# A change to a kernel

A Trainium2 kernel in raw Bass. Each change is traced through the code before it is run; then its result is given, and at the end why.

## The inputs

The reference program's inputs, by name, type and shape:

~~~text
x: float32 [6250, 256]
src: int32 [100000]
dst: int32 [100000]
edge_attr_64: float32 [100000, 64]
edge_weight: float32 [100000]
L0_gnn_ln_g: float32 [256]
L0_gnn_ln_b: float32 [256]
L0_gnn_Wq: float32 [256, 256]
L0_gnn_bq: float32 [256]
L0_gnn_Wk: float32 [256, 256]
L0_gnn_bk: float32 [256]
L0_gnn_Wv: float32 [256, 256]
L0_gnn_bv: float32 [256]
L0_gnn_Wo: float32 [256, 256]
L0_gnn_bo: float32 [256]
L0_gnn_Wdk: float32 [256, 64]
L0_gnn_bdk: float32 [256]
L0_gnn_Wdv: float32 [256, 64]
L0_gnn_bdv: float32 [256]
L0_ffn_Wr: float32 [256, 8]
L0_ffn_br: float32 [8]
L0_ffn_ln_g: float32 [8, 256]
L0_ffn_ln_b: float32 [8, 256]
L0_ffn_W1: float32 [8, 256, 1024]
L0_ffn_b1: float32 [8, 1024]
L0_ffn_W2: float32 [8, 1024, 256]
L0_ffn_b2: float32 [8, 256]
~~~

## The kernel

This version passes the check below. Parts that the changes do not touch are left out, as marked.

~~~python
import math
from contextlib import ExitStack
import concourse.bass as bass
from concourse import mybir
P = 128
N = 6250
E = 100000
D = 256
R = 64
NE = 8
HID = 1024
DC = D // P
KC = HID // P
NT = -(-N // P)
ET = -(-E // P)
EPS = 1e-5
CUT = 5.0
U = 12
PAIRS = U // 2
ITEMS_IT = 2 * U
CH = 120
HALVES_CH = CH // U
# ... lines 23 to 32 left out
FULL = ET // P
REST = ET - FULL * P
G256 = 2 * P
SGS = (2 * NT * P + NE * G256) // G256
# ... lines 37 to 41 left out
I32 = mybir.dt.int32
# ... lines 43 to 47 left out
def ds(start, size):
    return bass.ds(start, size)
# ... lines 50 to 75 left out
def slot_free(eng, sem, n, per=1):
# ... lines 77 to 80 left out
        self.eng, self.sem, self.n = eng, sem, 0
# ... lines 82 to 85 left out
def build_program(nc, a, out):
    ctx = ExitStack()
    with ctx:
        def dram(name, shape, dt=F32):
# ... lines 90 to 101 stand in the diff
            return in_use[-1]
# ... lines 103 to 106 left out
        def outer(name, shape, dt=F32):
            return ctx.enter_context(nc.sbuf_tensor(name, shape, dt))
# ... lines 109 to 114 stand in the diff
        ln_s = outer("ln_s", [P, 8, NT])
        slot_i = outer("slot_i", [P, NT, 2], I32)
        w_top = outer("w_top", [P, NT, 2])
# ... lines 118 to 120 left out
        agg = agg_room.enter_context(nc.sbuf_tensor("agg", [P, NT * D], F32))[:, :]
        with ExitStack() as first_room:
# ... lines 123 to 129 stand in the diff
            junk = first("junk", [P, ET])
        q_hi = q_room.enter_context(nc.sbuf_tensor("q_hi", [P, NT * D], F32R, side="right"))[:, :]
        q_lo = q_room.enter_context(nc.sbuf_tensor("q_lo", [P, NT * D], F32R, side="right"))[:, :]
# ... lines 133 to 163 left out
        with ExitStack() as s1:
            def sb(name, shape, dt=F32):
                return s1.enter_context(nc.sbuf_tensor(name, shape, dt))
            def ps(name, shape):
                return s1.enter_context(nc.psum_tensor(name, shape, F32))
            def sem(name):
                return named(name)
            xt = agg.rearrange("p (t d) -> p t d", d=D)
            wqkv = sb("wqkv", [P, DC, 3 * D])
            g_col = sb("g_col", [P, DC])
            b_col = sb("b_col", [P, DC])
            b_rep = sb("b_rep", [P, DC, P])
            bias_in = sb("bias_in", [1, 3 * D])
            bias_all = sb("bias_all", [P, 3 * D])
            normed = sb("normed", [P, 2, D])
            wqkv_hi = sb("wqkv_hi", [P, DC, 3 * D], F32R)
            wqkv_lo = sb("wqkv_lo", [P, DC, 3 * D], F32R)
# ... lines 181 to 186 left out
            block_f = sb("block_f", [P, 2, FULL + 1])
# ... lines 188 to 198 left out
            last_col = sb("last_col", [P, 1])
# ... lines 200 to 205 stand in the diff
            ew_g = sb("ew_g", [P, P])
            ew_turn = sb("ew_turn", [P, P])
            ew_whole = sb("ew_whole", [P, P], I32)
            half_pi = sb("half_pi", [P, 1])
            metas = sb("metas", [P, 3, P])
            rel_b = sb("rel_b", [P, P], BF16)
            meta_out = sb("meta_out", [P, HALVES_CH, 3, U])
            tp = ps("tp", [P, 2, 512])
            proj = ps("proj", [P, 2, 1024])
            meta_ps = ps("meta_ps", [P, 512])
            s_x = [sem(f"s_x{k}") for k in range(7)]
            s_w = sem("s_w")
            s_bin = sem("s_bin")
            s_const = sem("s_const")
# ... lines 220 to 224 left out
            s_fold = sem("s_fold")
            s_bias_mm = sem("s_bias_mm")
            s_bias = sem("s_bias")
# ... lines 228 to 238 left out
            gate = sem("gate1")
            s_res = sem("s_res")
# ... lines 241 to 253 stand in the diff
            sin_made = sem("sin_made")
# ... lines 255 to 260 stand in the diff
            block = s1.enter_context(nc.Block())
            def more_chunks(eng):
                return eng.value_load(n_run[0:1, 1:2], min_val=CH_IN + 1, max_val=MAX_CH)
            G = NT // 7
            x_rows = a["x"].rearrange("(t p) d -> p t d", p=P)
            @block.sync
            def _(sp):
                sp.sem_inc(chunk_stored, 64)
# ... lines 269 to 300 stand in the diff
                sp.sem_inc(gate_sp1, 1)
            @block.gpsimd
            def _(pool):
                c = Chain(pool, s_const)
                c(pool.memset(ones[:, :], 1.0))
                c(pool.affine_select(out=ident[:, :], in_=ones[:, :], compare_op=ALU.is_equal, fill=0.0, base=0,
                                     pattern=[[-1, P]], channel_multiplier=1))
                c(pool.iota(iota_free[:, :], pattern=[[1, P]], base=0, channel_multiplier=0,
# ... lines 309 to 314 stand in the diff
                          allow_small_or_imprecise_dtypes=True).then_inc(s_iota, 1)
# ... lines 316 to 331 left out
                def between(k, u):
                    if u == 0 and not (isinstance(k, int) and k == CH_IN):
                        gather_chunk(k)
                over_tiles_and_chunks(pool, split_q, between)
# ... lines 336 to 353 stand in the diff
                    slot_free(act, transposed[s], n)
                    act.sem_inc(gate, 1)
                    act.activation(normed[:, s, :], agg[:, ds(t * D, D)], ACT.Identity, scale=rstd2[:, ds(t, 1)],
                                   bias=bias_s[:, ds(t, 1)]).then_inc(normed_made[s], 1)
                    act.activation(agg[:, ds(t * D, D)], agg[:, ds(t * D, D)], ACT.Identity,
                                   scale=tmp_a[:, ds(t, 1)], bias=bias_r[:, ds(t, 1)]).then_inc(res_made, 1)
                def round_turned(s, n):
                    slot_free(act, projected[s], n)
                    act.sem_inc(gate, 1)
                    act.wait_ge(transposed[s], n + 1)
                    act.sem_inc(gate, 1)
                    act.activation(turned_hi[:, s, :], tp[:, s, 0:D], ACT.Copy).then_inc(rounded[s], 1)
# ... lines 366 to 371 left out
                def store_res(t):
                    act.wait_ge(res_made, t + 1)
                    act.sem_inc(gate, 1)
                    act.dma_start(res_table[ds(t * P, P), :], agg[:, ds(t * D, D)]).then_inc(s_res, 16)
                def turn_weights(k):
                    act.wait_ge(turn_ready, k + 1)
                    act.sem_inc(gate, 1)
                    act.activation(ew_turn[0:CH, :], ew_turn[0:CH, :], ACT.Sin, scale=-2.0 * math.pi,
                                   bias=half_pi[0:CH, 0:1]).then_inc(sin_made, 1)
                def between(c, u):
                    if u == 2 and not (isinstance(c, int) and c == 0):
                        turn_weights(c - 1)
# ... lines 384 to 393 stand in the diff
                def tile_ranges():
# ... lines 395 to 398 left out
                    for k, op in ((0, ALU.min), (1, ALU.max)):
                        c(dve.tensor_reduce(least[:, k, 0:FULL], dst_rows[:, 0:FULL, :], AX, op))
                        c(dve.tensor_reduce(least[0:REST, k, FULL:FULL + 1], dst_rows[0:REST, FULL, :], AX, op))
                    c(dve.tensor_copy(block_i[:, :, :], least[:, :, :]))
                    c(dve.tensor_scalar(block_i[:, :, :], block_i[:, :, :], 7, None, ALU.arith_shift_right))
# ... lines 404 to 415 stand in the diff
                    c(dve.scalar_tensor_tensor(out=junk[:, :], in0=iota_row[:, :], scalar=-float(ET),
                                               in1=meets[:, :], op0=ALU.add, op1=ALU.mult))
                    c(dve.tensor_reduce(of_block[:, 1:2], junk[:, :], AX, ALU.min))
                    c(dve.tensor_scalar(of_block[:, 1:2], of_block[:, 1:2], float(ET), None, ALU.add))
                    c(dve.tensor_tensor(of_block[:, 0:1], of_block[:, 2:3], of_block[:, 1:2], ALU.subtract))
                    c(dve.tensor_scalar(pairs_i[:, :], of_block[:, 0:1], 0.0, 1.0, ALU.max, ALU.add))
                    c(dve.tensor_scalar(pairs_i[:, :], pairs_i[:, :], 1, None, ALU.arith_shift_right))
                    c(dve.tensor_scalar(of_block[:, 0:1], pairs_i[:, :], 2.0, None, ALU.mult))
                    c(dve.tensor_scalar(of_block[:, 2:3], of_block[:, 2:3], -1.0, None, ALU.add))
                    for m in range(3):
                        c(dve.tensor_scalar(spread[:, m, :], ident[:, :], of_block[:, m:m + 1], None, ALU.mult))
                    dve.sem_inc(s_spread, 1)
                def item_counts():
                    dve.wait_ge(s_by_block, 1)
                    c(dve.tensor_copy(by_block[:, :, :].rearrange("p m b -> p (m b)"), meta_ps[:, 0:3 * P]))
                    c(dve.tensor_tensor_scan(upto[:, :], ones[:, 0:NT], by_block[:, 0, 0:NT], 0.0, ALU.mult, ALU.add))
                    c(dve.tensor_tensor(offset[:, :], by_block[:, 1, 0:NT], upto[:, :], ALU.subtract))
                    c(dve.tensor_tensor(offset[:, :], offset[:, :], by_block[:, 0, 0:NT], ALU.add))
                    c(dve.tensor_scalar(count[:, 0:1], upto[:, NT - 1:NT], 1.0 / CH, None, ALU.mult))
                    c(dve.tensor_scalar(junk[:, 0:MAX_CH], iota_row[:, 0:MAX_CH], count[:, 0:1], None, ALU.is_lt,
                                        ALU.add, accum_out=n_f[:, 1:2]))
                    c(dve.tensor_scalar(n_f[:, 0:1], n_f[:, 1:2], -1.0, -float(CH), ALU.add, ALU.mult))
                    c(dve.tensor_tensor(count[:, 0:1], upto[:, NT - 1:NT], n_f[:, 0:1], ALU.add))
                    c(dve.tensor_scalar(count[:, 0:1], count[:, 0:1], 1.0 / ITEMS_IT, None, ALU.mult))
                    c(dve.tensor_scalar(junk[:, 0:CH // ITEMS_IT], iota_row[:, 0:CH // ITEMS_IT], count[:, 0:1], None,
                                        ALU.is_lt, ALU.add, accum_out=n_f[:, 0:1]))
                    c(dve.tensor_scalar(count[:, 0:1], n_f[:, 1:2], -1.0, float(CH // ITEMS_IT), ALU.add, ALU.mult))
                    c(dve.tensor_tensor(n_f[:, 0:1], n_f[:, 0:1], count[:, 0:1], ALU.add))
                    c(dve.tensor_scalar(n_f[:, 0:1], n_f[:, 0:1], -1.0, None, ALU.add))
# ... lines 445 to 478 stand in the diff
                    dve.wait_ge(rounded[s], n + 1)
                    dve.tensor_tensor(turned_lo[:, s, :], tp[:, s, 0:D], turned_hi[:, s, :].bitcast(F32),
                                      ALU.subtract).then_inc(copied[s], 1)
                def evacuate(t, s, n, last):
# ... lines 483 to 486 left out
                    dve.tensor_tensor(kv_out[:, s, :], proj[:, s, 0:2 * D], bias_all[:, 0:2 * D], ALU.add) \
                        .then_inc(evacuated[s], 1)
# ... lines 489 to 495 stand in the diff
                        nonlocal done
                        done += 1
                        ins.then_inc(s_link, 1)
                        dve.wait_ge(s_link, so_far + done)
                    return link
# ... lines 501 to 511 left out
                def place_tiles(link):
# ... lines 513 to 515 left out
                    dve.tensor_copy(tab_i[:, 0:1], tile_col[:, :]).then_inc(tiles_known, 1)
# ... lines 517 to 520 left out
                def prepare(k, link):
# ... lines 522 to 525 left out
                    dve.scalar_tensor_tensor(out=ew_turn[0:CH, :], in0=ew_turn[0:CH, :], scalar=-1.0,
                                             in1=ew_turn[0:CH, :], op0=ALU.mult, op1=ALU.max).then_inc(turn_ready, 1)
                    dve.tensor_copy(metas[0:CH, 0, :], src_g[0:CH, :]).then_inc(metas_made, 1)
# ... lines 529 to 532 left out
                def cut_off(k, link):
                    dve.wait_ge(sin_made, k + 1)
# ... lines 535 to 544 stand in the diff
                    dve.tensor_copy(meta_out[:, :, 0, :].bitcast(I32), turned[0])
                    for m in range(1, 3):
                        ins = dve.tensor_copy(meta_out[:, :, m, :], turned[m])
                    ins.then_inc(meta_copied, 1)
                link = None
                def between(k, u):
                    nonlocal link
# ... lines 552 to 564 stand in the diff
                    elif u == 5 and more:
# ... lines 566 to 568 left out
                with dve.Fori(CH_IN, more_chunks(dve)) as k:
                    link = linker(LINKS * k)
# ... lines 571 to 592 stand in the diff
                    slot_free(pe, copied[s], n)
                    pe.wait_ge(normed_made[s], n + 1)
                    for k in range(DC):
                        mm = pe.transpose(tp[:, s, k * P:(k + 1) * P], normed[:, s, k * P:(k + 1) * P], ident[:, :])
                    mm.then_inc(transposed[s], 1)
                def products(t, s, n, last):
# ... lines 599 to 604 left out
                    for lo, hi in ((0, 512), (512, 3 * D)):
                        for i, (x, w, k) in enumerate(parts):
                            mm = pe.matmul(proj[:, s, lo:hi], x[:, s, k * P:(k + 1) * P], w[:, k, lo:hi],
# ... lines 608 to 614 stand in the diff
                def between(k, u):
                    if u == 4 and not (isinstance(k, int) and k == 0):
# ... lines 617 to 623 left out
        with ExitStack() as s3:
            def sb(name, shape, dt=F32):
                return s3.enter_context(nc.sbuf_tensor(name, shape, dt))
            def ps(name, shape):
                return s3.enter_context(nc.psum_tensor(name, shape, F32))
# ... lines 629 to 637 stand in the diff
            part_sel = sb("part_sel", [P, 2])
# ... lines 639 to 649 left out
            onehot = sb("onehot", [P, 3, 2, P])
# ... lines 651 to 657 stand in the diff
            s_wd = sem("s_wd")
# ... lines 659 to 665 stand in the diff
            rel_landed = [sem(f"rel_landed{g}") for g in range(GROUPS)]
# ... lines 667 to 669 left out
            gate_pool = sem("gate_pool3")
# ... lines 671 to 714 left out
            def _(sp):
                sp.dma_start(w_in, a["wd_t"]).then_inc(s_wd, 16)
                sp.wait_ge(s_blank, 2)
                for r in (0, R):
                    sp.dma_start(b_in[r:r + 2, :], a["bd"]).then_inc(s_wd, 16)
                    sp.dma_start(part_sel[r:r + 2, :], a["part_sel"]).then_inc(s_wd, 16)
                def half_step(h, half):
# ... lines 722 to 730 left out
                    for p in range(PAIRS):
                        if p % 2 == 0:
                            group_done(sp, turned, half - 1, p // 2)
                            sp.dma_start(rel_in[:, p // 2, :],
                                         rel_rows[ds(half * U + 2 * p, 4), :].rearrange("u e -> (u e)")
                                         .unsqueeze(0).to_broadcast([P, 4 * P])).then_inc(rel_landed[p // 2], 16)
# ... lines 737 to 746 left out
                    sp.dma_start(meta_in[:, h, :, :].rearrange("p k u -> p (k u)"),
                                 meta_cols[ds(half, 1), :, U:3 * U].rearrange("a p m -> (a p) m")) \
                        .then_inc(meta_landed[h], 16)
# ... lines 750 to 758 stand in the diff
                    two = slice(2 * g, 2 * g + 2)
                    pool.tensor_tensor(ea_lo[:, two, :], ea_in[:, two, :], ea_hi[:, two, :].bitcast(F32),
                                       ALU.subtract).then_inc(ea_split[g], 1)
                def half_step(h, half):
# ... lines 763 to 768 stand in the diff
                            pool.indirect_dma_start(kv_in[:, u, :], None, kv_table,
                                                    bass.IndirectOffsetOnAxis(ap=src_i[:, h, u:u + 1], axis=0)) \
# ... lines 771 to 775 left out
            def _(act):
# ... lines 777 to 783 stand in the diff
# ... lines 784 to 788 left out
                def one_hots_t(half, g):
# ... lines 790 to 793 left out
                    act.activation(distance, rel_in[:, g, :], ACT.Abs, bias=neg_part[:, 0:1]).then_inc(turned[g], 1)
# ... lines 795 to 798 left out
                    act.activation(onehot_t[:, g, :], distance, ACT.Relu, bias=1.0,
                                   scale=-1.0).then_inc(onehot_t_made[g], 1)
# ... lines 801 to 827 left out
            def _(pe):
                pe.wait_ge(s_w_parts, 4)
# ... lines 830 to 945 left out
        with ExitStack() as s4:
            def sb(name, shape, dt=F32):
                return s4.enter_context(nc.sbuf_tensor(name, shape, dt))
            def ps(name, shape):
                return s4.enter_context(nc.psum_tensor(name, shape, F32))
# ... lines 951 to 1043 left out
            def sb(name, shape, dt=F32):
                return s5.enter_context(nc.sbuf_tensor(name, shape, dt))
# ... lines 1046 to 1054 left out
            rows = sb("rows", [P, NT])
            numbers = sb("numbers", [P, SGS + 1])
# ... lines 1057 to 1222 left out
        def late(name, shape, dt=F32):
            return raw_room.enter_context(nc.sbuf_tensor(name, shape, dt))
# ... lines 1225 to 1227 left out
        gains = late("gains", [P, NE * DC])
# ... lines 1229 to 1238 left out
        with ExitStack() as s6:
# ... lines 1240 to 1250 left out
            G = NT // 7
            @block.sync
            def _(sp):
                for tile, name in ((gains[:, :], "ffn_g"), (offs[:, :], "ffn_b"), (b1_cols[:, :], "b1")):
                    sp.dma_start(tile, a[name]).then_inc(small_landed, 16)
                sp.dma_start(b2_rows[:, :], a["b2"].to_broadcast([P, NE * D])).then_inc(small_landed, 16)
                for e in range(2):
                    if e:
# ... lines 1259 to 1265 stand in the diff
                sp.wait_ge(out_set, 16 * 7)
# ... lines 1267 to 1298 left out
        with ExitStack() as s7:
            def sb(name, shape, dt=F32):
                return s7.enter_context(nc.sbuf_tensor(name, shape, dt))
            def ps(name, shape):
                return s7.enter_context(nc.psum_tensor(name, shape, F32))
# ... lines 1304 to 1307 left out
            live = sb("live", [P, 2])
# ... lines 1309 to 1318 stand in the diff
            warm = sb("warm", [P, 1])
            xt_ps = ps("xt_ps", [P, DC, G256])
            h_ps = ps("h_ps", [P, KC, G256])
# ... lines 1322 to 1328 left out
            x_rounded = named("x_rounded")
# ... lines 1330 to 1333 left out
            h_split = named("h_split")
# ... lines 1335 to 1341 stand in the diff
            gate7p, gate7a, gate7w = named("gate7p"), named("gate7a"), named("gate7w")
# ... lines 1343 to 1349 left out
            def _(pool):
# ... lines 1351 to 1353 left out
                def split(e, s):
# ... lines 1355 to 1357 left out
                    for m, (hi, lo) in enumerate(flat_parts(s)):
                        pool.tensor_copy(hi, raw[m][:, :]).then_inc(weights_split, 1)
# ... lines 1360 to 1362 left out
                def scatter(e):
                    with pool.Fori(bound(e + 1), bound(e + 2)) as g:
# ... lines 1365 to 1372 stand in the diff
# ... lines 1373 to 1380 left out
            def _(sp):
# ... lines 1382 to 1395 left out
                sp.wait_ge(xs_landed, 16 * n + 32)
# ... lines 1397 to 1406 stand in the diff
                def turn(g):
                    pe.wait_ge(xs_landed, 16 * g + 16)
                    for k in range(2):
                        for c in range(DC):
                            mm = pe.transpose(xt_ps[:, c, k * P:(k + 1) * P], xs[:, k, c * P:(c + 1) * P], ident[:, :])
                    mm.then_inc(x_turned, 1)
                def layer1(g, s):
                    pe.wait_ge(x_split, g + 1)
                    for j in range(KC):
# ... lines 1416 to 1419 left out
                        for i, (w, x, c) in enumerate(parts):
                            mm = pe.matmul(h_ps[:, j, :], w[:, c, j * P:(j + 1) * P], x[:, c, :],
                                           start=(i == 0), stop=(i == len(parts) - 1))
                        if j % 2:
                            mm.then_inc(h_made, 1)
                def layer2(g, s):
                    pe.wait_ge(y_taken, g + 1)
                    for j in range(KC):
# ... lines 1428 to 1430 left out
                        for k in range(2):
                            for i, (x, w) in enumerate(parts):
                                mm = pe.matmul(y_ps[:, k, 0:D], x[:, j, k * P:(k + 1) * P], w[:, j, :],
                                               start=(j == 0 and i == 0), stop=(j == KC - 1 and i == 2))
                    mm.then_inc(y_made, 1)
                turn(0)
                with pe.Fori(0, NE // 2) as pair:
                    for s in range(2):
# ... lines 1439 to 1441 left out
                        first = pe.value_load(bounds[0:1, ds(e + 1, 1)], min_val=0, max_val=SGS)
# ... lines 1443 to 1447 left out
            def _(act):
# ... lines 1449 to 1455 stand in the diff
                with act.Fori(0, n) as g:
# ... lines 1457 to 1459 left out
                    for b in range(BANKS):
# ... lines 1461 to 1471 stand in the diff
            def _(dve):
                dve.sem_inc(y_taken, 1)
                links = Chain(dve, s_link7)
                LINKS = 6
                def take_tags():
                    dve.tensor_copy(raw_tags[:, :, :], xs[:, :, D:XW]).then_inc(tags_taken, 1)
                for k in range(2):
                    links(dve.tensor_scalar(dump[:, k:k + 1], iota_part[:, :], float(DUMP + k * P), None, ALU.add))
                def read_tags(link, e):
                    link(dve.tensor_copy(gate_of[:, :].unsqueeze(2), raw_tags[:, :, ds(e, 1)]))
                    link(dve.tensor_tensor(row_of[:, :], raw_tags[:, :, NE], dump[:, :], ALU.subtract))
# ... lines 1483 to 1493 stand in the diff
                take_tags()
# ... lines 1495 to 1498 left out
                def group(g):
                    following = expert(dve, g + 1)
                    done = 0
                    def link(ins):
                        nonlocal done
                        done += 1
                        ins.then_inc(s_link7, 1)
                        dve.wait_ge(s_link7, g * LINKS + (links.n + done))
# ... lines 1507 to 1518 stand in the diff
                                      b2_rows[:, ds(e * D, D)].unsqueeze(1).to_broadcast([P, 2, D]), ALU.add) \
# ... lines 1520 to 1539 left out
    def padded(v, rows, fill=0):
# ... lines 1541 to 1578 left out
~~~

## The check

Each version is built for the chip and then run in the instruction-level simulator with its race detector on. The run must end, and the outputs must be finite and agree with the reference within bounds. A version can fail by a data race, a semaphore race, a deadlock, NaN or inf, wrong values, a read of memory that it has not written, or a refusal by the build. The simulator fills memory that was never written with NaN and refuses most reads of bytes that still belong to an earlier tile. The race detector takes semaphore waits and drains, with what follows from them, as order. Queue order serves between TensorE's matmuls and transposes, except in the row-tile case below; on another engine it does not order a compute instruction's write after an earlier compute instruction's read, whatever the distance. It also counts as data races, when nothing orders them, two engines on one PSUM bank and 32-partition quadrant, reads included; two matmuls from different row tiles of one tiling mode into one bank and quadrant; and two Pool instructions in which different Q7 cores both read or both write the same 16 partitions, the cores being counted from each operand's start partition. A wait on an engine's compute instruction covers its earlier compute instructions. Most reads of SBUF or PSUM bytes last written under another tensor's name are refused, padding included.

## Change 1, to the kernel above

~~~diff
--- before.py
+++ after.py
@@ -90,12 +90,10 @@
             return nc.dram_tensor(name, shape, dt, kind="Internal").ap()
         kv_table = dram("kv_table", [NT * P, 2 * D])
         res_table = dram("res_table", [NT * P, D])
-        range_rows = dram("range_rows", [2, (FULL + 1) * P])
         meta_cols = dram("meta_cols", [MAX_ITEMS // U, P, 3 * U])
         rel_rows = dram("rel_rows", [MAX_ITEMS, P], BF16)
         item_tab = dram("item_tab", [2, MAX_ITEMS], I32)
         slot_x = dram("slot_x", [(SGS + 2) * G256, XW])
-        acc = dram("acc", [NT * P + 2 * P, D])
         in_use = []
         def named(name):
             in_use.append(nc.alloc_semaphore(name))
@@ -109,6 +107,7 @@
         ident = outer("ident", [P, P])
         iota_free = outer("iota_free", [P, P])
         iota_part = outer("iota_part", [P, 1])
+        neg_part = outer("neg_part", [P, 1])
         ones = outer("ones", [P, P])
         n_run = outer("n_run", [P, 2], I32)
         stats = outer("stats", [P, NT, 6])
@@ -123,7 +122,6 @@
             def first(name, shape, dt=F32):
                 return first_room.enter_context(nc.sbuf_tensor(name, shape, dt, side="right"))
             dst_rows = first("dst_rows", [P, FULL + 1, P], I32)
-            ranges = first("ranges", [P, 2, ET])
             meets = first("meets", [P, ET])
             spread = first("spread", [P, 3, P])
             iota_row = first("iota_row", [P, ET])
@@ -200,6 +198,7 @@
             void_col = sb("void_col", [P, 1])
             base_col = sb("base_col", [P, 1])
             tab_i = sb("tab_i", [P, 2], I32)
+            tab_kept = sb("tab_kept", [P, 2], I32)
             tab_out = sb("tab_out", [P, 2], I32)
             src_g = sb("src_g", [P, P], I32)
             dst_g = sb("dst_g", [P, P], I32)
@@ -241,13 +240,14 @@
             s_dst = sem("s_dst")
             s_c2 = sem("s_c2")
             s_blocks = sem("s_blocks")
-            s_rng_st = sem("s_rng_st")
+            s_meets = sem("s_meets")
             s_rng = sem("s_rng")
             s_iota = sem("s_iota")
             s_spread = sem("s_spread")
             s_by_block = sem("s_by_block")
             s_count = sem("s_count")
             s_link = sem("s_link")
+            agg_blank = sem("agg_blank")
             tiles_known = sem("tiles_known")
             gathered = sem("gathered")
             turn_ready = sem("turn_ready")
@@ -255,6 +255,7 @@
             metas_made = sem("metas_made")
             metas_turned = sem("metas_turned")
             meta_copied = sem("meta_copied")
+            tiles_given = sem("tiles_given")
             chunk_stored = sem("chunk_stored")
             gate_p = sem("gate_p1")
             gate_sp1 = sem("gate_sp1")
@@ -269,32 +270,38 @@
                 sp.dma_start(dst_rows[:, 0:FULL, :],
                              a["dst"][0:FULL * P, :].rearrange("(c p) e -> p c e", p=P)).then_inc(s_dst, 16)
                 sp.dma_start(dst_rows[0:REST, FULL, :], a["dst"][FULL * P:ET, :]).then_inc(s_dst, 16)
-                for k in range(7):
-                    sp.dma_start(xt[:, k * G:(k + 1) * G, :], x_rows[:, k * G:(k + 1) * G, :]).then_inc(s_x[k], 16)
                 sp.dma_start(wqkv[:, :, :], a["wqkv_t"].rearrange("(c p) n -> p c n", p=P)).then_inc(s_w, 16)
                 sp.dma_start(g_col[:, :], a["gnn_g"]).then_inc(s_w, 16)
                 sp.dma_start(b_col[:, :], a["gnn_b"]).then_inc(s_w, 16)
                 sp.dma_start(bias_in[:, :], a["bqkv"]).then_inc(s_bin, 16)
+                for k in range(7):
+                    sp.dma_start(xt[:, k * G:(k + 1) * G, :], x_rows[:, k * G:(k + 1) * G, :]).then_inc(s_x[k], 16)
                 def store(t, s, n, last):
                     sp.wait_ge(evacuated[s], 2 * (n + 1))
                     sp.dma_start(kv_table[ds(t * P, P), :], kv_out[:, s, :]).then_inc(kv_stored[s], 16)
-                def store_chunk(k):
-                    sp.wait_ge(meta_copied, k + 1)
-                    sp.dma_start(meta_cols[ds(k * HALVES_CH, HALVES_CH)].rearrange("h p m -> p h m"),
-                                 meta_out[:, :, :, :].rearrange("p h k u -> p h (k u)")).then_inc(chunk_stored, 16)
+                def store_tiles(k):
+                    sp.wait_ge(tiles_given, k + 1)
                     sp.dma_start(rel_rows[ds(k * CH, CH), :], rel_b[0:CH, :]).then_inc(chunk_stored, 16)
                     with nc.allow_non_contiguous_dma(reason="one number a partition"):
                         for m in range(2):
                             sp.dma_start(item_tab[m, ds(k * CH, CH)].unsqueeze(1), tab_out[0:CH, m:m + 1]) \
                                 .then_inc(chunk_stored, 16)
+                def store_metas(k):
+                    sp.wait_ge(meta_copied, k + 1)
+                    sp.dma_start(meta_cols[ds(k * HALVES_CH, HALVES_CH)].rearrange("h p m -> p h m"),
+                                 meta_out[:, :, :, :].rearrange("p h k u -> p h (k u)")).then_inc(chunk_stored, 16)
                 def between(c, u):
-                    if u == 4 and not (isinstance(c, int) and c == 0):
-                        store_chunk(c - 1)
+                    if not (isinstance(c, int) and c == 0):
+                        if u == 3:
+                            store_tiles(c - 1)
+                        elif u == 4:
+                            store_metas(c - 1)
                 over_tiles_and_chunks(sp, store, between)
                 sp.wait_ge(s_count, 1)
                 chunks = more_chunks(sp)
                 with sp.Fori(CH_IN, chunks) as k:
-                    store_chunk(k)
+                    store_tiles(k)
+                    store_metas(k)
                 sp.wait_ge(kv_stored[0], 16 * (NT // 2 + 1))
                 sp.wait_ge(kv_stored[1], 16 * (NT // 2))
                 sp.wait_ge(chunk_stored, 64 * chunks + 64)
@@ -309,6 +316,7 @@
                             allow_small_or_imprecise_dtypes=True))
                 c(pool.iota(iota_part[:, :], pattern=[[0, 1]], base=0, channel_multiplier=1,
                             allow_small_or_imprecise_dtypes=True))
+                pool.tensor_scalar(neg_part[:, :], iota_part[:, :], -1.0, None, ALU.mult).then_inc(s_iota, 1)
                 pool.iota(iota_row[:, :], pattern=[[1, ET]], base=0, channel_multiplier=0,
                           allow_small_or_imprecise_dtypes=True).then_inc(s_iota, 1)
                 pool.iota(j_col[:, :], pattern=[[0, 1]], base=-CH, channel_multiplier=1,
@@ -336,18 +344,8 @@
                 pool.wait_ge(s_count, 1)
                 with pool.Fori(CH_IN, more_chunks(pool)) as k:
                     gather_chunk(k)
-                pool.wait_ge(s_res, 16 * NT)
-                pool.memset(agg, 0.0).then_inc(s_const, 1)
             @block.scalar
             def _(act):
-                act.wait_ge(s_blocks, 1)
-                for k in range(2):
-                    with nc.allow_non_contiguous_dma(reason="a column of seven numbers a partition"):
-                        act.dma_start(range_rows[k].rearrange("(c p) -> p c", p=P), block_f[:, k, :]) \
-                            .then_inc(s_rng_st, 16)
-                act.wait_ge(s_rng_st, 32)
-                act.dma_start(ranges[:, :, :], range_rows[:, 0:ET].unsqueeze(0).to_broadcast([P, 2, ET])) \
-                    .then_inc(s_rng, 16)
                 norm_roots(act, s_root, s_var)
                 act.wait_ge(s_scales, 1)
                 def normalise(t, s, n, last):
@@ -384,10 +382,15 @@
                 over_tiles_and_chunks(act, step, between)
                 round_turned((NT - 1) % 2, (NT - 1) // 2)
                 store_res(NT - 1)
+                act.wait_ge(s_res, 16 * NT)
+                act.sem_inc(gate, 1)
+                for k in range(7):
+                    act.activation(agg[:, k * G * D:(k + 1) * G * D], ones[:, 0:1].to_broadcast([P, G * D]), ACT.Copy,
+                                   scale=0.0).then_inc(agg_blank, 1)
                 act.wait_ge(s_count, 1)
                 with act.Fori(CH_IN, more_chunks(act)) as k:
                     turn_weights(k)
-                act.wait_ge(s_res, 16 * NT)
+                act.wait_ge(agg_blank, 7)
             @block.vector
             def _(dve):
                 c = Chain(dve, s_c2)
@@ -404,12 +407,12 @@
                     c(dve.tensor_copy(block_f[:, :, :], block_i[:, :, :]))
                     dve.sem_inc(s_blocks, 1)
                 def block_ranges():
-                    dve.wait_ge(s_rng, 16)
-                    dve.wait_ge(s_iota, 2)
-                    dve.wait_ge(s_const, 4)
-                    c(dve.tensor_scalar(meets[:, :], ranges[:, 0, :], iota_part[:, 0:1], None, ALU.is_le))
-                    c(dve.scalar_tensor_tensor(out=meets[:, :], in0=ranges[:, 1, :], scalar=iota_part[:, 0:1],
+                    dve.wait_ge(s_rng, 2)
+                    dve.wait_ge(s_iota, 3)
+                    c(dve.tensor_scalar(meets[:, :], proj[:, 0, 0:ET], iota_part[:, 0:1], None, ALU.is_le))
+                    c(dve.scalar_tensor_tensor(out=meets[:, :], in0=proj[:, 1, 0:ET], scalar=iota_part[:, 0:1],
                                                in1=meets[:, :], op0=ALU.is_ge, op1=ALU.mult))
+                    dve.sem_inc(s_meets, 1)
                     c(dve.scalar_tensor_tensor(out=junk[:, :], in0=iota_row[:, :], scalar=1.0, in1=meets[:, :],
                                                op0=ALU.add, op1=ALU.mult))
                     c(dve.tensor_reduce(of_block[:, 2:3], junk[:, :], AX, ALU.max))
@@ -445,34 +448,37 @@
                     c(dve.tensor_scalar(n_f[:, 1:2], n_f[:, 1:2], float(CH_IN + 1), None, ALU.max))
                     c(dve.tensor_copy(n_run[:, :], n_f[:, :]))
                     dve.sem_inc(s_count, 1)
+                def fold_weights():
+                    dve.wait_ge(s_w, 48)
+                    dve.wait_ge(s_const, 4)
+                    for k in range(DC):
+                        dve.tensor_scalar(b_rep[:, k, :], ones[:, :], b_col[:, k:k + 1], None, ALU.mult) \
+                            .then_inc(s_fold, 1)
+                    for k in range(DC):
+                        dve.tensor_scalar(wqkv_hi[:, k, :], wqkv[:, k, :], g_col[:, k:k + 1], None, ALU.mult) \
+                            .then_inc(s_fold, 1)
+                    dve.wait_ge(s_fold, 2 * DC)
+                    for k in range(DC):
+                        dve.scalar_tensor_tensor(out=wqkv_lo[:, k, :], in0=wqkv[:, k, :], scalar=g_col[:, k:k + 1],
+                                                 in1=wqkv_hi[:, k, :].bitcast(F32), op0=ALU.mult,
+                                                 op1=ALU.subtract).then_inc(s_fold, 1)
                 tile_ranges()
+                fold_weights()
                 for k in range(7):
+                    if k == 1:
+                        block_ranges()
+                    elif k == 4:
+                        item_counts()
                     dve.wait_ge(s_x[k], 16)
                     with dve.Fori(k * G, (k + 1) * G) as t:
                         dve.bn_stats(stats[:, ds(t, 1), :].rearrange("p a b -> p (a b)"), agg[:, ds(t * D, D)]) \
                             .then_inc(s_stats, 1)
-                    if k == 4:
-                        block_ranges()
-                    elif k == 5:
-                        item_counts()
+                dve.wait_ge(s_bias_mm, 1)
+                dve.tensor_copy(bias_all[:, :], proj[:, 0, 0:3 * D]).then_inc(s_bias, 1)
                 dve.wait_ge(s_stats, NT)
                 c = Chain(dve, s_chain)
                 norm_scales(dve, s_root, c, s_var, 0)
                 dve.tensor_scalar(tmp_a, rstd, 1.0, None, ALU.add).then_inc(s_scales, 1)
-                dve.wait_ge(s_w, 48)
-                dve.wait_ge(s_const, 4)
-                for k in range(DC):
-                    dve.tensor_scalar(b_rep[:, k, :], ones[:, :], b_col[:, k:k + 1], None, ALU.mult).then_inc(s_fold, 1)
-                dve.wait_ge(s_bias_mm, 1)
-                for k in range(DC):
-                    dve.tensor_scalar(wqkv_hi[:, k, :], wqkv[:, k, :], g_col[:, k:k + 1], None, ALU.mult) \
-                        .then_inc(s_fold, 1)
-                dve.wait_ge(s_fold, 2 * DC)
-                for k in range(DC):
-                    dve.scalar_tensor_tensor(out=wqkv_lo[:, k, :], in0=wqkv[:, k, :], scalar=g_col[:, k:k + 1],
-                                             in1=wqkv_hi[:, k, :].bitcast(F32), op0=ALU.mult, op1=ALU.subtract) \
-                        .then_inc(s_fold, 1)
-                dve.tensor_copy(bias_all[:, :], proj[:, 0, 0:3 * D]).then_inc(s_bias, 1)
                 dve.wait_ge(s_bias, 1)
                 def copy(s, n):
                     slot_free(dve, projected[s], n)
@@ -489,7 +495,7 @@
                     slot_free(dve, q_split[s], n)
                     dve.tensor_tensor(q_out[:, s, :], proj[:, s, 2 * D:3 * D], bias_all[:, 2 * D:3 * D],
                                       ALU.add).then_inc(evacuated[s], 1)
-                LINKS = 19
+                LINKS = 20
                 def linker(so_far):
                     done = 0
                     def link(ins):
@@ -535,10 +541,12 @@
                     link(dve.tensor_scalar(ew_turn[0:CH, :], ew_turn[0:CH, :], 0.5, 0.5, ALU.mult, ALU.add))
                     link(dve.tensor_tensor(metas[0:CH, 2, :], metas[0:CH, 2, :], ew_turn[0:CH, :], ALU.mult))
                     dve.sem_inc(metas_made, 1)
-                def keep_tiles(k):
+                def keep_tiles(link):
+                    link(dve.tensor_copy(tab_kept[:, :], tab_i[:, :]))
+                def give_tiles(k):
                     dve.wait_ge(chunk_stored, 64 * k + 64)
-                    dve.tensor_copy(tab_out[:, :], tab_i[:, :])
-                    dve.tensor_copy(rel_b[0:CH, :], metas[0:CH, 1, :]).then_inc(metas_made, 1)
+                    dve.tensor_copy(tab_out[:, :], tab_kept[:, :])
+                    dve.tensor_copy(rel_b[0:CH, :], metas[0:CH, 1, :]).then_inc(tiles_given, 1)
                 def copy_metas(k):
                     dve.wait_ge(metas_turned, k + 1)
                     turned = [meta_ps[:, m * P:m * P + CH].rearrange("p (h u) -> p h u", u=U) for m in range(3)]
@@ -552,13 +560,14 @@
                     begun = not (isinstance(k, int) and k == 0)
                     more = not (isinstance(k, int) and k == CH_IN)
                     if u == 0:
-                        link = linker(LINKS * k - 2 if begun else 0)
+                        link = linker(LINKS * k - 3 if begun else 0)
                         if begun:
-                            keep_tiles(k - 1)
+                            keep_tiles(link)
                         if more:
                             find_tiles(link)
                             place_tiles(link)
                     elif u == 3 and begun:
+                        give_tiles(k - 1)
                         cut_off(k - 1, link)
                     elif u == 4 and begun:
                         copy_metas(k - 1)
@@ -571,22 +580,33 @@
                     find_tiles(link)
                     place_tiles(link)
                     prepare(k, link)
-                    keep_tiles(k)
+                    keep_tiles(link)
+                    give_tiles(k)
                     cut_off(k, link)
                     copy_metas(k)
             @block.tensor
             def _(pe):
+                def bias_products():
+                    pe.wait_ge(s_fold, DC)
+                    pe.wait_ge(s_w, 48)
+                    pe.wait_ge(s_bin, 16)
+                    for lo, hi in ((0, 512), (512, 3 * D)):
+                        for k in range(DC):
+                            pe.matmul(proj[:, 0, lo:hi], b_rep[:, k, :], wqkv[:, k, lo:hi], start=(k == 0), stop=False)
+                        mm = pe.matmul(proj[:, 0, lo:hi], ones[0:1, :], bias_in[:, lo:hi], start=False, stop=True)
+                    mm.then_inc(s_bias_mm, 1)
+                pe.wait_ge(s_const, 4)
+                pe.wait_ge(s_blocks, 1)
+                for k in range(2):
+                    for i in range(FULL + 1):
+                        mm = pe.matmul(proj[:, k, i * P:(i + 1) * P], block_f[:, k, i:i + 1].to_broadcast([P, P]),
+                                       ident[:, :], start=True, stop=True)
+                    mm.then_inc(s_rng, 1)
+                pe.wait_ge(s_meets, 1)
+                bias_products()
                 pe.wait_ge(s_spread, 1)
                 pe.matmul(meta_ps[:, 0:3 * P], ones[:, :], spread[:, :, :].rearrange("p m b -> p (m b)"),
                           start=True, stop=True).then_inc(s_by_block, 1)
-                pe.wait_ge(s_fold, DC)
-                pe.wait_ge(s_w, 48)
-                pe.wait_ge(s_bin, 16)
-                for lo, hi in ((0, 512), (512, 3 * D)):
-                    for k in range(DC):
-                        pe.matmul(proj[:, 0, lo:hi], b_rep[:, k, :], wqkv[:, k, lo:hi], start=(k == 0), stop=False)
-                    mm = pe.matmul(proj[:, 0, lo:hi], ones[0:1, :], bias_in[:, lo:hi], start=False, stop=True)
-                mm.then_inc(s_bias_mm, 1)
                 pe.wait_ge(s_fold, 3 * DC)
                 pe.wait_ge(s_bias, 1)
                 def transposes(s, n):
@@ -608,7 +628,7 @@
                                            start=(i == 0), stop=(i == len(parts) - 1))
                     mm.then_inc(projected[s], 1)
                 def turn_metas(k):
-                    pe.wait_ge(metas_made, 3 * k + 3)
+                    pe.wait_ge(metas_made, 2 * k + 2)
                     for m in range(3):
                         mm = pe.transpose(meta_ps[:, m * P:m * P + CH], metas[0:CH, m, :], ident[0:CH, 0:CH])
                     mm.then_inc(metas_turned, 1)
@@ -629,9 +649,9 @@
             def sem(name):
                 return named(name)
             kv_in = sb("kv_in", [P, U, 2 * D])
-            w_in = kv_in[:, 0, :]
-            b_in = kv_in[:, 1, :]
-            b_hi = kv_in[:, 2, :]
+            w_in = kv_in[:, U - 1, :]
+            b_in = kv_in[:, U - 2, :]
+            b_hi = kv_in[:, U - 3, :]
             w_hi = sb("w_hi", [P, 2 * D], F32R)
             w_lo = sb("w_lo", [P, 2 * D], F32R)
             b_parts = sb("b_parts", [P, 2 * D], F32R)
@@ -651,7 +671,6 @@
             logit = sb("logit", [P, 3, 2])
             gated = sb("gated", [P, 3, 2])
             factor = sb("factor", [P, 3, 2])
-            neg_part = sb("neg_part", [P, 1])
             dkv = ps("dkv", [P, 3, 2, 2 * D])
             q_ps = ps("q_ps", [P, 2, D])
             agg_ps = ps("agg_ps", [P, 512])
@@ -659,7 +678,6 @@
             s_w_hi = sem("s_w_hi")
             s_w_parts = sem("s_w_parts")
             s_blank = sem("s_blank")
-            s_npart = sem("s_npart")
             kv_landed = [sem(f"kv_landed{u}") for u in range(U)]
             ea_landed = [sem(f"ea_landed{p}") for p in range(PAIRS)]
             meta_landed = [sem(f"meta_landed{h}") for h in range(2)]
@@ -750,9 +768,6 @@
                 half_steps(sp, half_step)
             @block.gpsimd
             def _(pool):
-                pool.wait_ge(s_w_parts, 4)
-                pool.sem_inc(gate_pool, 1)
-                pool.tensor_scalar(neg_part[:, :], iota_part[:, :], -1.0, None, ALU.mult).then_inc(s_npart, 1)
                 def rest_of_edges(half, g):
                     group_done(pool, ea_rounded, half, g)
                     pool.sem_inc(gate_pool, 1)
@@ -763,6 +778,9 @@
                     pool.wait_ge(src_landed[h], landed(h, half))
                     pool.sem_inc(gate_pool, 1)
                     for p in range(PAIRS):
+                        if isinstance(half, int) and half == 0 and 2 * p + 1 == U - 3:
+                            pool.wait_ge(s_w_parts, 4)
+                            pool.sem_inc(gate_pool, 1)
                         done(pool, sum_made, (1 - h, half - 1, p))
                         pool.sem_inc(gate_pool, 1)
                         for u in (2 * p, 2 * p + 1):
@@ -777,7 +795,6 @@
                 act.wait_ge(s_wd, 80)
                 act.activation(w_hi[:, :], w_in, ACT.Copy).then_inc(s_w_hi, 1)
                 act.activation(b_hi.bitcast(F32R), b_in, ACT.Copy).then_inc(s_w_hi, 1)
-                act.wait_ge(s_npart, 1)
                 def round_edges(half, g):
                     for p in (2 * g, 2 * g + 1):
                         act.wait_ge(ea_landed[p], 32 * half + 32)
@@ -1259,7 +1276,7 @@
                         sp.wait_ge(first_split, 4)
                     load_weights(sp, e, first_landed)
                 for k in range(7):
-                    sp.dma_start(acc[k * G * P:(k + 1) * G * P, :].rearrange("(t p) d -> p t d", p=P),
+                    sp.dma_start(out[k * G * P:(k + 1) * G * P, :].rearrange("(t p) d -> p t d", p=P),
                                  qx[:, k * G * D:(k + 1) * G * D].rearrange("p (t d) -> p t d", d=D)) \
                         .then_inc(out_set, 16)
                 sp.wait_ge(small_landed, 64)
@@ -1309,10 +1326,8 @@
             dump = sb("dump", [P, 2])
             row_i = sb("row_i", [P, 2], I32)
             weighed = sb("weighed", [P, 2, D])
-            xe = sb("xe", [P, DC, G256])
             x_hi = sb("x_hi", [P, DC, G256], F32R)
             x_lo = sb("x_lo", [P, DC, G256], F32R)
-            h = sb("h", [P, KC, G256])
             h_hi = sb("h_hi", [P, KC, G256], F32R)
             h_lo = sb("h_lo", [P, KC, G256], F32R)
             y = sb("y", [P, 2, D])
@@ -1335,7 +1350,6 @@
             y_made = named("y_made")
             y_taken = named("y_taken")
             y_added = named("y_added")
-            out_stored = named("out_stored")
             tags_taken = named("tags_taken")
             y_weighed = named("y_weighed")
             s_link7 = named("s_link7")
@@ -1365,8 +1379,9 @@
                         pool.wait_ge(y_weighed, g + 1)
                         pool.sem_inc(gate7w, 1)
                         for k in range(2):
-                            pool.indirect_dma_start(acc, bass.IndirectOffsetOnAxis(ap=row_i[:, k:k + 1], axis=0),
-                                                    weighed[:, k, :], None, compute_op=ALU.add) \
+                            pool.indirect_dma_start(out, bass.IndirectOffsetOnAxis(ap=row_i[:, k:k + 1], axis=0),
+                                                    weighed[:, k, :], None, bounds_check=NT * P - 1,
+                                                    oob_is_err=False, compute_op=ALU.add) \
                                 .then_inc(y_added, 16)
                 load_weights(pool, 2, raw_landed)
                 scatter(0)
@@ -1397,10 +1412,6 @@
                 sp.sem_inc(gate7s, 1)
                 sp.wait_ge(y_added, 32 * n)
                 sp.sem_inc(gate7s, 1)
-                for k in range(7):
-                    rows = slice(k * (NT // 7) * P, (k + 1) * (NT // 7) * P)
-                    sp.dma_start(out[rows, :], acc[rows, :]).then_inc(out_stored, 16)
-                sp.wait_ge(out_stored, 16 * 7)
             @block.tensor
             def _(pe):
                 pe.sem_inc(y_made, 1)
@@ -1449,7 +1460,7 @@
                 def round_x(g):
                     act.wait_ge(xe_made, DC * g + DC)
                     act.sem_inc(gate7a, 1)
-                    act.activation(x_hi[:, :, :], xe[:, :, :], ACT.Copy).then_inc(x_rounded, 1)
+                    act.activation(x_hi[:, :, :], xt_ps[:, :, :], ACT.Copy).then_inc(x_rounded, 1)
                 round_x(0)
                 act.activation(warm[:, :], b1_cols[:, 0:1], ACT.Gelu)
                 n = groups(act)
@@ -1461,11 +1472,11 @@
                         act.wait_ge(h_made, BANKS * g + (b + 1))
                         act.sem_inc(gate7a, 1)
                         for j in (2 * b, 2 * b + 1):
-                            act.activation(h[:, j, :], h_ps[:, j, :], ACT.Gelu,
+                            act.activation(h_ps[:, j, :], h_ps[:, j, :], ACT.Gelu,
                                            bias=b1_cols[:, ds(e * KC + j, 1)]).then_inc(gelu_made, 1)
                         act.wait_ge(gelu_made, KC * g + (2 * b + 2))
                         act.sem_inc(gate7a, 1)
-                        act.activation(h_hi[:, 2 * b:2 * b + 2, :], h[:, 2 * b:2 * b + 2, :], ACT.Copy) \
+                        act.activation(h_hi[:, 2 * b:2 * b + 2, :], h_ps[:, 2 * b:2 * b + 2, :], ACT.Copy) \
                             .then_inc(h_rounded, 1)
                     round_x(g + 1)
             @block.vector
@@ -1483,11 +1494,11 @@
                 def norm_x(g, e):
                     dve.wait_ge(x_turned, g + 1)
                     for c in range(DC):
-                        dve.tensor_scalar(xe[:, c, :], xt_ps[:, c, :], gains[:, ds(e * DC + c, 1)],
+                        dve.tensor_scalar(xt_ps[:, c, :], xt_ps[:, c, :], gains[:, ds(e * DC + c, 1)],
                                           offs[:, ds(e * DC + c, 1)], ALU.mult, ALU.add).then_inc(xe_made, 1)
                 def split_x(g):
                     dve.wait_ge(x_rounded, g + 1)
-                    dve.tensor_tensor(x_lo[:, :, :], xe[:, :, :], x_hi[:, :, :].bitcast(F32), ALU.subtract) \
+                    dve.tensor_tensor(x_lo[:, :, :], xt_ps[:, :, :], x_hi[:, :, :].bitcast(F32), ALU.subtract) \
                         .then_inc(x_split, 1)
                 first_expert = expert(dve, 0)
                 norm_x(0, first_expert)
@@ -1507,12 +1518,12 @@
                     for b in range(BANKS):
                         if b == 2:
                             norm_x(g + 1, following)
-                            take_tags()
                         dve.wait_ge(h_rounded, BANKS * g + (b + 1))
-                        dve.tensor_tensor(h_lo[:, 2 * b:2 * b + 2, :], h[:, 2 * b:2 * b + 2, :],
+                        dve.tensor_tensor(h_lo[:, 2 * b:2 * b + 2, :], h_ps[:, 2 * b:2 * b + 2, :],
                                           h_hi[:, 2 * b:2 * b + 2, :].bitcast(F32), ALU.subtract) \
                             .then_inc(h_split, 1)
                     split_x(g + 1)
+                    take_tags()
                     e = expert(dve, g)
                     dve.wait_ge(y_made, g + 2)
                     dve.tensor_tensor(y[:, :, :], y_ps[:, :, 0:D],
~~~

### Trace

1. The diff, hunk by hunk.
- DRAM: `range_rows` and `acc` go.
- SBUF: `neg_part` moves to outer, `ranges` goes, `tab_kept` comes. Semaphores `s_meets`, `agg_blank`, `tiles_given` come; `s_rng_st` goes.
- SP: `x` loads move after the weights; `store_chunk` becomes `store_tiles` (u 3) and `store_metas` (u 4).
- Pool: adds `neg_part`, loses the agg memset. ACT: loses the range DMAs, blanks agg in seven pieces.
- DVE: ranges come from `proj`, weights fold early, `bias_all` is copied after the stats; LINKS is 20, `keep_tiles` is split.
- PE: range matmuls into `proj`, bias products moved, `metas_made` threshold 2k+2.
- Stage 3: weight staging moves to kv slots 11, 10, 9; `s_npart` goes; Pool waits at one pair.
- Stages 6 and 7: `out` replaces `acc`, with a bounds check; `xe` and `h` go, PSUM is updated in place, `take_tags` moves.

2. Range matmuls. ET = 782, FULL = 6, REST = 14. For k = 0, 1 and i = 0..6, `block_f[:, k, i:i+1].to_broadcast([P, P])` is stationary and `ident` moving, so out[m, n] = sum over p of block_f[p] * ident[p, n] = block_f[n]. Columns reach 896 of 1024. i = 0..3 fill the first bank and i = 4..6 the second, so no matmul crosses a bank. Both operands are SBUF fp32. Every matmul has `start=True`, and nothing accumulates, so clearing bits harms nothing. Block numbers are small integers, so the products are exact.

3. Could partitions 14..127 of column 6 bring NaN into that sum? The old reader used only 0:ET; now one NaN would poison all 128 columns. The initialisation of `least` is in left-out lines. However, `block_f` is copied from int32 `block_i` after an integer shift, and an int32 source cannot give NaN. Any finite integer times 0 is 0. The suspicion closes on `dve.tensor_copy(block_f..., block_i...)`.

4. Order around `proj`. PE waits `s_const` 4 (ones, ident, iota_free, iota_part) and `s_blocks` 1. It posts `s_rng` once per k; DVE waits 2. DVE reads `proj[:, 0, 0:782]` and then `proj[:, 1, 0:782]`, each with at most one PSUM tensor input, both through the chain; then comes `dve.sem_inc(s_meets, 1)`. PE writes the bias into `proj[:, 0]` only after `s_meets`. DVE copies it after `s_bias_mm`, and PE's tile products wait for `s_bias`. No bank is shared at one time.

5. Deadlock there? DVE: tile_ranges, fold (`s_w` 48 from three DMAs, `s_const` 4), stats 0, block_ranges, stats 1..3, item_counts. PE: ranges, bias (needs `s_fold` 2, `s_bin`), then `s_spread`, `s_by_block`. `s_spread` comes from block_ranges, before DVE waits for `s_by_block`. No cycle. `s_fold` has one incrementing engine: b_rep makes 2, hi makes 4, lo makes 6. PE at 2 may see more, which is harmless. `c` is still the `s_c2` chain in both moved functions, since the rebinding follows the loop. The removed `s_const` wait in block_ranges is made earlier in fold_weights.

6. `s_iota` gets neg_part, iota_row and j_col, so the wait for 3 covers all. `neg_part` reads `iota_part` after its chained iota. In stage 3 it is an outer tensor, written in an earlier block.

7. Agg blanking. The DMA stores read agg; ACT waits `s_res` 16*49. Its own in-place writes are covered by `res_made` 49 in `store_res(48)`, and the normalising reads come earlier on ACT. DVE's stats reads precede `s_scales`. Seven pieces of 7*256 columns cover 49*256. `ones` was complete before DVE's fold, hence before `s_scales`. Copy with scale 0 of a one gives 0. `act.wait_ge(agg_blank, 7)` ends it.

8. Chunk counts. Start 64; each chunk adds 48 (rel, two tab) and 16 (metas). give_tiles(0) needs 64, give_tiles(1) 128, give_tiles(k) 64k+64. `store_tiles(k)` waits for `tiles_given` k+1, so no increment of chunk k can stand in for an older one. The same wait protects `meta_out`, because copy_metas(k) follows on DVE.

9. Link counts. Cut_off has two links and keep_tiles now one, 20 a chunk. Step 0 makes 17 = 20-3. Step 1 starts at 17, adds keep 1, find/place, cut 2, prepare: 37 = 40-3. Step CH_IN adds 3 and ends at 20*CH_IN, the loop's start. Each Fori trip makes 20. Matches `LINKS * k - 3`.

10. Is `tab_kept` or metas plane 1 overwritten before use? `tab_i` is saved through a link before find_tiles. `rel_b` is copied at u 3; the printed prepare runs at u 5, and its plane 1 lines are left out. The cut_off links after the copy order later overwrites. `metas_made` has prepare's 1 and cut_off's 1: 2k+2 for chunk k; prepare of the next chunk runs after copy_metas has waited for `metas_turned`.

11. SP at u 3 waits for DVE at u 3, whose `chunk_stored` count rests on SP's u 4 of the step before. ACT's sine at u 2 needs only the earlier prepare. No cycle appears.

12. Stage 3. Staging is in slots 11, 10, 9. Pool's condition 2p+1 == 9 holds at p = 4, before slots 8 and 9; 10 and 11 follow in issue order behind the wait. Slots 0..7 hold no staging. This needs the first half to come as the integer 0; `half_steps` is left out, so no fault rests on it.

13. `out`. Seven copies initialise rows 0..6271 and `out_set` is waited at 112. The old final copy used the same rows, so the shape fits. The accumulate then skips rows above 6271. The surplus 256 rows of `acc` were there only for the dump rows. The end waits for `y_added` 32*n.

14. `xt_ps`, 2*256*4 = 2048 bytes, is one bank. DVE writes in place, ACT reads after `xe_made` 2g+2, DVE splits after `x_rounded` g+1. May PE's turn(g+1) overwrite before the split of g? layer1(g) waits for `x_split` g+1. The group's call order is left out, but turn ahead of layer1 would already have raced norm_x(0), so the wait precedes it.

15. `h_ps`, 8 KiB, four banks. ACT touches bank b after `h_made`, rewrites it, waits `gelu_made`, rounds, posts `h_rounded`; DVE then subtracts while ACT is at b+1. Is layer1(g+1) free to overwrite before DVE's last read? It waits for `x_split` g+2, which DVE posts after all four h splits of g. That closes it. The writes are fp32 and each subtraction has one PSUM input, as the Trainium skill's PSUM page requires.

16. `take_tags` now follows split_x(g+1). It still reads xs of g+1, since norm_x has waited for `x_turned` and `take_tags` itself posts `tags_taken`, and SP reloads xs only after that count. It precedes the y operations, whose dependent wait covers it before the tags are read. No earlier step needs the next xs, so no deadlock.

17. Weighing. No fault is found. The riskiest new access is DVE's late read of `h_ps` against the next layer1, closed by `pe.wait_ge(x_split, g + 1)`. What remains rests on left-out `half_steps` and on the bounds-checked accumulate. The forecast is a pass.

Verdict before the run: it passes the check (chance of passing: 83 in 100).

### Result

The version passed the check. It also gave the right result on a Trainium2 chip.

## Why change 1 passed

A near version failed with a data race:

~~~text
RaceCondition: Single-core race (core 0)
WRITE(kv_in) without proper synchronization with prior op READ(kv_in) which is Activation instruction #214, but this WRITE is only synchronized with Activation instructions through #213. The current op is SDMA packets on SWDGE queue 0 (qPoolDynamic) engines 0,1,2,3,4,5,6,7,8,9,10,11,12,13,14,15 (#24 on engine 0).
Prior Instruction I-3256 : ACT Activation wait:S[s_wd]>=80 out=[dt.float32r@w_hi_set:[[512, 128], [1, 512]]] in=[dt.float32@kv_in_set:[[6144, 128], [1, 512]], 0, 1, 0] func=ActivationFunctionType.Copy  update:S[s_w_hi]++1
[cut]
~~~

From that version to this one:

~~~diff
--- before.py
+++ after.py
@@ -650,7 +650,7 @@
                 return named(name)
             kv_in = sb("kv_in", [P, U, 2 * D])
-            w_in = kv_in[:, 0, :]
-            b_in = kv_in[:, 1, :]
-            b_hi = kv_in[:, 2, :]
+            w_in = kv_in[:, U - 1, :]
+            b_in = kv_in[:, U - 2, :]
+            b_hi = kv_in[:, U - 3, :]
             w_hi = sb("w_hi", [P, 2 * D], F32R)
             w_lo = sb("w_lo", [P, 2 * D], F32R)
@@ -779,4 +779,7 @@
                     pool.sem_inc(gate_pool, 1)
                     for p in range(PAIRS):
+                        if isinstance(half, int) and half == 0 and 2 * p + 1 == U - 3:
+                            pool.wait_ge(s_w_parts, 4)
+                            pool.sem_inc(gate_pool, 1)
                         done(pool, sum_made, (1 - h, half - 1, p))
                         pool.sem_inc(gate_pool, 1)
~~~

The easiest place to break is the start of stage 3. The kernel before the change opened Pool with `pool.wait_ge(s_w_parts, 4)`, which held every gather into `kv_in` until the staged weights there had been split. This change removes that wait along with the `neg_part` computation.

The near version still staged in slots 0, 1 and 2 and lacked the wait inside the loop. Its message names ACT I-3256, which waits `S[s_wd]>=80` and reads `kv_in` at offset 0, 512 columns wide. That is `w_in` in slot 0, being copied to `w_hi`. The unordered write is an SWDGE transfer into `kv_in`, likely the first gather, at u = 0; the message prints no destination slot.

Here the staging sits in slots 11, 10 and 9. The condition `2 * p + 1 == U - 3` holds at p = 4, so `pool.wait_ge(s_w_parts, 4)` stands before the gathers of slots 8 to 11. Slots 0 to 7 hold no staged data and need no such wait. The deciding rule comes from the check and the message: a gather's write must be ordered by a semaphore after ACT's read of the same bytes. The version also gave the right result on the chip.

The trace in hindsight. The forecast was right, and step 12 closes the place that failed in the near version. Step 8 is false in "The same wait protects `meta_out`": the wait just named is SP's on `tiles_given`, while the protection is DVE's `dve.wait_ge(chunk_stored, 64 * k + 64)` in `give_tiles`, ahead of `copy_metas(k)`. Step 14's "would already have raced norm_x(0)" is a guess, since the call order and SP's reload waits are left out; the later `take_tags()` likely helps there. Step 16's "SP reloads xs only after that count" also rests on left-out lines, as do step 3 on `least` and step 12 on `half_steps`. The pass settles the doubts about the integer first half and the bounds-checked accumulate into `out` for this run.

To carry over. When a change removes an engine's opening wait together with the small computation behind it, list every later write on that engine that the wait also held back, above all gathers into a buffer reused as staging, and find the wait that now precedes each reused slot.
